# A change to a kernel

A Trainium2 kernel in raw Bass. Each change is traced through the code before it is run; then its result is given, and at the end why.

## The inputs

From the reference program:

~~~python
kernel_name = 'mk_decoder_preln_d1_seqx_r8_1b7959'
~~~

The reference program's inputs, by name, type and shape:

~~~text
x: float32 [128, 64, 128]
ctx_1024: float32 [128, 64, 128]
L0_attn_wq: float32 [128, 128]
L0_attn_bq: float32 [128]
L0_attn_wk: float32 [128, 128]
L0_attn_bk: float32 [128]
L0_attn_wv: float32 [128, 128]
L0_attn_bv: float32 [128]
L0_attn_wo: float32 [128, 128]
L0_attn_bo: float32 [128]
L0_xattn_Wq: float32 [128, 128]
L0_xattn_bq: float32 [128]
L0_xattn_Wk: float32 [128, 128]
L0_xattn_bk: float32 [128]
L0_xattn_Wv: float32 [128, 128]
L0_xattn_bv: float32 [128]
L0_xattn_Wo: float32 [128, 128]
L0_xattn_bo: float32 [128]
L0_ffn_norm_scale: float32 [128]
L0_ffn_w_router: float32 [8, 128]
L0_ffn_w_up: float32 [8, 512, 128]
L0_ffn_w_down: float32 [8, 128, 256]
~~~

## The kernel

This version passes the check below. Parts that the changes do not touch are left out, as marked.

~~~python
from contextlib import ExitStack
import math
import concourse.bass as bass
from concourse import mybir
F32, BF16 = mybir.dt.float32, mybir.dt.bfloat16
I32, U32 = mybir.dt.int32, mybir.dt.uint32
ALU = mybir.AluOpType
ACT = mybir.ActivationFunctionType
AX = mybir.AxisListType
P = 128
B, L, E, H = 128, 64, 128, 16
D = E // H
T = B * L
NT = T // P
GT = 4
NG = NT // GT
GW = GT * P
NE, HID, TOPK = 8, 256, 2
# ... lines 19 to 22 left out
XS = NXI // 2
# ... lines 24 to 29 left out
DEST, EXPERT, GATE, SLOPE, MEAN = E, E + 1, E + 3, E + 5, E + 6
# ... lines 31 to 48 left out
HALF = E // 2
def need(eng, sem, count):
    if not (isinstance(count, int) and count <= 0):
        eng.wait_ge(sem, count)
def bcast_rows(ap, rows, first, width):
    return bass.AP(ap.tensor, first, [[0, rows], [1, width]])
def build(nc, x, ctx_t, ctx_r, wqkv_p, b_all, wo, wq2, wk2, wv2t, wo2, bq2, bk2, bv2, scale, w_router, w_experts,
          tri, stri, ident, iota, dest, walk, place, late_in, out):
    with ExitStack() as ctx:
        def sb(name, shape, dt=F32):
            return ctx.enter_context(nc.sbuf_tensor(name, shape, dt))
# ... lines 60 to 67 left out
        wqkv = sb("wqkv", [P, 3 * E])
        wo_s, wq2_s, wk2_s, wv2t_s, wo2_s = (sb(n, [P, E]) for n in ("wo_s", "wq2_s", "wk2_s", "wv2t_s", "wo2_s"))
        bq2_s, bk2_s, bv2_s, scale_s = sb("bq2_s", [P, 1]), sb("bk2_s", [P, 1]), sb("bv2_s", [P, 1]), sb("scale_s", [P, 1])
        q_shift, wkk = sb("q_shift", [P, 3]), sb("wkk", [P, E + 1])
        wvo_s, bv2_wide = sb("wvo_s", [P, E]), sb("bv2_wide", [P, P])
        wr_s = sb("wr_s", [P, NE])
        w_s = sb("w_s", [P, NE * W_E])
        diag = w_s[:, 0:L * L].rearrange("p (t l) -> p t l", t=L)
        late = w_s[:, L * L:L * L + L // OCT * L].rearrange("p (t l) -> p t l", t=L // OCT)
        late_of = w_s[:, L * L + L // OCT * L:L * L + L // OCT * L + P]
        tri_s, stri_s, id_s = sb("tri_s", [P, P]), sb("stri_s", [P, P]), sb("id_s", [P, P])
        iota_s = sb("iota_s", [P, 162])
        row_of, tile_of_row, row_weight = (iota_s[:, 159 + j:160 + j] for j in range(3))
        iota2 = sb("iota2", [P, P, 2], BF16)
        tile2 = sb("tile2", [P, NT], BF16)
        walk_s = sb("walk_s", [P, (NTAB + 1) * NPAIR + 3])
        sums_of = walk_s[:, 0:NTAB * NPAIR].rearrange("p (m c) -> p m c", m=NTAB)
        pair_of = walk_s[:, NTAB * NPAIR:(NTAB + 1) * NPAIR]
        step_a, step_b, step_code = (walk_s[:, (NTAB + 1) * NPAIR + j:(NTAB + 1) * NPAIR + j + 1] for j in range(3))
# ... lines 87 to 91 left out
        ones3 = sb("ones3", [P, P], BF16)
# ... lines 93 to 95 left out
        vo_f, vo_r, vo_a, vo_b = (sb(f"vo_{n}", [3, E]) for n in ("f", "r", "a", "b"))
# ... lines 97 to 103 left out
        xh = sb("xh", [P, GT, E])
        xT = sb("xT", [P, GW])
        ex, rl = [sb(f"ex{i}", [P, 2 * E]) for i in range(2)], [sb(f"rl{i}", [P, 2 * E]) for i in range(2)]
        v8 = [sb(f"v8_{i}", [P, E]) for i in range(2)]
        qk = [sb(f"qk{i}", [P, GT, 2 * E]) for i in range(2)]
# ... lines 109 to 111 left out
        outer = [shared[:, i * D * E:(i + 1) * D * E] for i in range(GT)]
        R = sb("R", [P, (D + 1) * E])
        num = [sb(f"num{i}", [P, GT, E]) for i in range(2)]
        zq = sb("zq", [P, GT * E])
        den = sb("den", [P, GT * H])
        on = sb("on", [P, GT, E])
        oT = sb("oT", [P, GW])
# ... lines 119 to 123 left out
        x2T, k2T = sb("x2T", [P, GW]), sb("k2T", [P, GW])
        ct = [sb(f"ct{i}", [P, GW]) for i in range(2)]
# ... lines 126 to 137 left out
        xrT = sb("xrT", [P, GW])
        u_early = [qk[i // 2][:].rearrange("p t e -> p (t e)")[:, i % 2 * GW:(i % 2 + 1) * GW].rearrange("p (t e) -> p t e", t=GT)
# ... lines 140 to 144 left out
        top, first = sb("top", [P, TOPK, NT]), sb("first", [P, TOPK, NT])
# ... lines 146 to 167 left out
        class Selection:
            def __init__(self, p):
                def tile(at, width):
                    first_col = (p * (7 * NE + 2 * NPAIR) + at) * MAXB
                    return shared[:, first_col:first_col + width * MAXB].rearrange("p (m w) -> p m w", m=MAXB)
# ... lines 173 to 194 left out
        LATE += 4 * P + 4 * E
        silu = [[shared[:, LATE + k * HID:LATE + (k + 1) * HID] for k in (2 * i, 2 * i + 1)] for i in range(2)]
        hid = [[sb(f"hid{i}_{k}", [P, HID]) for k in range(2)] for i in range(2)]
        w_tile = [[ct[i][:], u[i][:].rearrange("p t e -> p (t e)")] for i in range(2)]
        eq, gt = [sb(f"eq{i}", [P, 2, TOPK]) for i in range(2)], [sb(f"gt{i}", [P, 2]) for i in range(4)]
# ... lines 200 to 209 stand in the diff
        bias_ch = sem("bias_ch")
        setup, padded = sem("setup"), sem("padded")
        x_in = sems("x_in", 2)
        ct_in = sems("ct_in", 2)
        a_st, a_mv, a_ve, a_rs, a_xh = sem("a_st"), sem("a_mv"), sem("a_ve"), sem("a_rs"), sem("a_xh")
        a_ex = sem("a_ex")
        a_mr, a_nb, c_mr, c_nb = sem("a_mr"), sem("a_nb"), sem("c_mr"), sem("c_nb")
        a_tr, a_xT, a_proj, a_pev, a_f, a_outer = (sem(n) for n in ("a_tr", "a_xT", "a_proj", "a_pev", "a_f", "a_outer"))
        b_run, b_mul, b_red = sem("b_run"), sem("b_mul"), sem("b_red")
        b_keys, b_dots = sem("b_keys"), sem("b_dots")
        c_den, c_rden, c_on, c_tr, c_oT, c_y, c_x1, c_st, c_mv, c_ve, c_rs = (
            sem(n) for n in ("c_den", "c_rden", "c_on", "c_tr", "c_oT", "c_y", "c_x1", "c_st", "c_mv", "c_ve", "c_rs"))
        d_xh, d_tr, d_xT, d_k, d_kT, d_gram, d_gd = (
            sem(n) for n in ("d_xh", "d_tr", "d_xT", "d_k", "d_kT", "d_gram", "d_gd"))
        w_mean, w_ch, kk_ch, kk_mm, kk_w = (sem(n) for n in ("w_mean", "w_ch", "kk_ch", "kk_mm", "kk_w"))
# ... lines 225 to 228 left out
        fold_wide, fold_mm, fold_w, fold_ch = (sem(n) for n in ("fold_wide", "fold_mm", "fold_w", "fold_ch"))
# ... lines 230 to 248 left out
        b_o2 = bias3[:, E:2 * E]
        b_vo = vo3[:].unsqueeze(1).broadcast_to([P, GT, E])
        def settle(eng):
            eng.sem_inc(settled, 1)
        def grp(n, i=None):
            if i is None:
                return n, n % 2, n // 2
            return 2 * i + n, n % 2, i + n // 2
        FIRST, LAST = -2, NG + 1
        def slots(eng, slot):
            for n in range(FIRST, 4):
                slot(n, None)
            with eng.Fori(2, (NG - 2) // 2) as i:
                slot(0, i)
                slot(1, i)
            for n in range(NG - 2, LAST + 1):
                slot(n, None)
        def stage(n, i, shift):
            if i is None and not 0 <= n + shift < NG:
# ... lines 268 to 273 left out
        def cross_slots(slot):
            for n in range(-1, NG + 4):
                slot(n)
        def cross_stage(n, shift):
            return grp(n + shift) if 0 <= n + shift < NG else None
        def batches_at(slots, n):
            return [(b, GT * g, GT * ng) for b, (g, ng) in enumerate(BATCHES) if slots[b] == n]
        def expert_stage(n, i, shift):
            j, m = n + shift, NXI + n + shift
            if i is None:
                return (j, m - XS, m % NX, m // NX) if -XS <= j < NT else None
            return UNROLL * i + j, UNROLL * i + m - XS, m % NX, UNROLL // NX * i + m // NX
        def items_of(i, j):
            return (1,) if i is None and j == -XS else (0, 1)
        def new_pair(j):
            return [((2 * (j + XS) + h) % NX, (2 * (j + XS) + h) // NX) for h in range(2)]
        def expert_of(load, packs, n, i, shift, h):
            at = n if i is None else UNROLL * i + n
# ... lines 292 to 306 left out
        dyn = bass.ds
        block = ctx.enter_context(nc.Block())
        @block.sync
        def _(sp):
            def x_load(i):
                for k in range(2):
                    need(sp, x_in[k], i * 16)
                    sp.dma_start(X[:, bass.ds((2 * i + k) * GT, GT), :],
                                 x[:, bass.ds((2 * i + k) * GT, GT), :]).then_inc(x_in[k], 16)
            x_load(0)
            n_w = 0
            for dst, src in ((wqkv[:], wqkv_p), (id_s[:], ident), (b_wide, bcast_rows(b_all, P, 0, 3 * E)),
                             (bias_f, bcast_rows(b_all, 3, 3 * E, NBIAS))):
                sp.dma_start(dst, src).then_inc(const_in, 16)
            for dst, src in ((wo_s[:], wo), (wq2_s[:], wq2), (wk2_s[:], wk2), (wv2t_s[:], wv2t),
                             (wo2_s[:], wo2), (bq2_s[:], bq2), (bk2_s[:], bk2), (bv2_s[:], bv2), (scale_s[:], scale),
                             (wr_s[:], w_router), (tri_s[:], tri), (stri_s[:], stri),
                             (iota_s[:], iota), (dest_s[:], dest), (walk_s[:], walk), (place_s[:], place),
                             (late_of, late_in)):
                sp.dma_start(dst, src).then_inc(w_in, 16)
                n_w += 16
            assert n_w == N_W
            with sp.Fori(1, NG // 2) as i:
                x_load(i)
            for k in range(2):
                sp.dma_start(ct[k][:], ctx_t[:, k * GW:(k + 1) * GW]).then_inc(ct_in[k], 16)
            def gram_store(g, p, r):
                sp.wait_ge(d_gd, g + 1)
                settle(sp)
                need(sp, gram_out[p], 16 * r)
                sp.dma_start(bass.AP(gram_d.tensor, g * (GT * P * 2 * L), [[2 * L, P], [P * 2 * L, GT], [1, 2 * L]]),
                             gd[p][:].rearrange("p t a b -> p t (a b)")).then_inc(gram_out[p], 16)
            def gram_and_context(i):
                for k in range(2):
                    g, p, r = grp(k, i)
                    gram_store(g, p, r)
                    sp.wait_ge(d_k, g + 1)
                    sp.dma_start(ct[p][:], ctx_t[:, bass.ds((g + 2) * GW, GW)]).then_inc(ct_in[p], 16)
            def diagonals(first, last):
                for k in range(2):
                    sp.wait_ge(gram_out[k], 16 * last // 2)
                a, n = first * 2 * GT, (last - first) * 2 * GT
                sp.dma_start(diag[a:a + n], bass.AP(gram_d.tensor, a * L * 2 * L, [[L * 2 * L, n], [2 * L + 1, L], [1, L]])
                             ).then_inc(diag_in, 16)
            for first, last in DIAG_PARTS:
                if first == 0:
                    gram_and_context(0)
                with sp.Fori(max(first // 2, 1), last // 2) as i:
                    gram_and_context(i)
                diagonals(first, last)
            def ctx_load(g, p, r):
                sp.dma_start(ct[p][:], ctx_r[:, dyn(g * GW, GW)]).then_inc(ct_in[p], 16)
            for g in (NG - 2, NG - 1):
                if g == NG - 1:
                    sp.wait_ge(d_k, NG)
                    for early in range(2):
                        ctx_load(*grp(early))
                sp.wait_ge(d_gd, g + 1)
                for h in range(2 if g < NG - 1 else 1):
                    first_b = (g - DIAG_PARTS[-1][1]) * 2 * GT + h
                    sp.dma_start(bass.AP(gram_t.tensor, first_b * PITCH, [[2 * L, L], [2 * PITCH, GT], [1, 2 * L]]),
# ... lines 368 to 370 left out
            sp.dma_start(late, bass.AP(gram_t.tensor, 0, [[PITCH // OCT, P], [2 * L + 1, L // OCT], [1, L]])
# ... lines 372 to 375 left out
            def circ_load(g, p, r):
                for h in range(2 if g >= 2 else 1):
                    src = bass.AP(prob_d.tensor, g * (GT * 2 * 2 * L) + (h * 2 * L + 1), [[1, L], [2 * 2 * L, GT], [1, L]])
                    sp.dma_start(circ[p][h * L:(h + 1) * L, :, h * L:(h + 1) * L], src).then_inc(circ_in[p], 16)
            sp.wait_ge(mean_ch, MEAN_STEPS)
            sp.dma_start(bass.AP(prob_d.tensor, 0, [[2 * L, P], [1, 2 * L]]), prob2[:].rearrange("p a l -> p (a l)")
# ... lines 382 to 386 left out
            def row_store(g):
# ... lines 388 to 392 left out
                sp.dma_start(bass.AP(xs_d.tensor, t * P * ROW, [[ROW, P], [P * ROW, GT], [1, ROW]]),
                             xs[:, t:t + GT, :]).then_inc(xs_out, 16)
            for g in range(NG - 2):
# ... lines 396 to 400 left out
                if g in LOADED:
                    own = slice(LOADED.index(g) * W_E, (LOADED.index(g) + 1) * W_E)
# ... lines 403 to 408 left out
        def _(pool):
# ... lines 410 to 412 left out
            pool.memset(ones3[:], 1.0).then_inc(setup, 1)
# ... lines 414 to 429 left out
            def features(g, p, r, k):
# ... lines 431 to 435 left out
                nc.gpsimd.tensor_tensor(qk[p][:, k, :], ex[k % 2][:], rl[k % 2][:], ALU.add).then_inc(a_f, 1)
            def outer_product(g, p, r, k):
                t = GT * g + k
                pool.wait_ge(a_f, t + 1)
                pool.wait_ge(a_pev, 3 * t + 3)
# ... lines 441 to 443 left out
                nc.gpsimd.tensor_tensor(
                    outer[k].rearrange("p (h e d) -> p h e d", h=H, e=D), vv.unsqueeze(3).broadcast_to([P, H, D, D]),
                    kk.unsqueeze(2).broadcast_to([P, H, D, D]), ALU.mult).then_inc(a_outer, 1)
            def slot(n, i):
# ... lines 448 to 450 left out
                if i is None and n == -1:
# ... lines 452 to 476 left out
            def cross_slot(n):
                e = cross_stage(n, 0)
                if e:
                    g, p, r = e
                    own = slice(GT * g, GT * g + GT)
# ... lines 482 to 495 left out
            def gather(m):
# ... lines 497 to 503 left out
                nc.gpsimd.indirect_dma_start(xg[q], None, xs_d[:, :], bass.IndirectOffsetOnAxis(ap=rows, axis=0)
                                             ).then_inc(xg_in[q], 16)
            def write_rows(j):
                q = j % NX
                pool.wait_ge(x_y, XS + j + 1)
                settle(pool)
                nc.gpsimd.indirect_dma_start(
                    out[:, :], bass.IndirectOffsetOnAxis(ap=xg[(NXI + j) % NX][:, DEST:DEST + 1].bitcast(U32), axis=0),
                    yg[q], None).then_inc(yg_out[q], 16)
            pool.wait_ge(xs_out, 16 * NG)
            pool.wait_ge(r_idx, 1)
            settle(pool)
# ... lines 516 to 519 left out
            for j in range(NT):
                if j + AHEAD < NT:
                    gather(NXI + j + AHEAD)
                write_rows(j)
            for q in range(NX):
# ... lines 525 to 542 stand in the diff
                act.wait_ge(b_dots, 2 * g + 2)
                nc.scalar.activation(den[:], den[:], ACT.Copy, bias=ATT_EPS).then_inc(c_den, 1)
            def negative_mean(g, p, mv, mv_sem, mr, mr_sem):
                act.wait_ge(mv_sem, GT * g + GT)
                nc.scalar.activation(mr[:], mv[p][:, :, 0], ACT.Copy, scale=-1.0).then_inc(mr_sem, 1)
            def norm(g, p, rs, rs_sem, mr, mr_sem, nb, nb_sem, dst, dst_sem, own=GT):
                act.wait_ge(rs_sem, g + 1)
                act.wait_ge(mr_sem, g + 1)
                for k in range(own):
                    nc.scalar.activation(nb[p][:, k:k + 1], mr[:, k:k + 1], ACT.Copy, bias=1.0, scale=rs[p][:, k:k + 1]).then_inc(nb_sem, 1)
                for k in range(own):
                    act.wait_ge(nb_sem, GT * g + k + 1)
                    nc.scalar.activation(dst[:, k, :], X[:, bass.ds(GT * g + k, 1), :].rearrange("p a b -> p (a b)"),
                                         ACT.Identity, bias=nb[p][:, k:k + 1], scale=rs[p][:, k:k + 1]).then_inc(dst_sem, 1)
            def slot(n, i):
# ... lines 558 to 564 stand in the diff
                if a1:
                    a_evac_xT(*a1)
                if d:
                    negative_mean(d[0], d[1], mv_c, c_mv, mr_c, c_mr)
                if a1:
                    a_evac_proj(*a1, 0)
                if c:
                    act.wait_ge(c_tr, c[0] + 1)
                    need(act, c_y, c[0])
                    nc.scalar.activation(oT[:], bank[5][:], ACT.Copy).then_inc(c_oT, 1)
                if a1:
                    a_evac_proj(*a1, 1)
                if d:
                    g, p, r = d
                    need(act, d_tr, g)
                    norm(g, p, rs_c, c_rs, mr_c, c_mr, nb_c, c_nb, xh2, d_xh, GT // 2 if i is None and g == NG - 1 else GT)
# ... lines 581 to 587 stand in the diff
                    a_evac_proj(*a1, 2)
                if b:
                    denominators(*b)
                if a0:
                    g, p, r = a0
                    need(act, a_tr, g)
                    negative_mean(g, p, mv_a, a_mv, mr_a, a_mr)
                    norm(g, p, rs_a, a_rs, mr_a, a_mr, nb_a, a_nb, xh, a_xh)
                if a1:
                    a_evac_proj(*a1, 3)
                if d:
# ... lines 599 to 601 left out
                    nc.scalar.activation(gd[p][:], bank[6][:, 0:GT * L].rearrange("p (t l) -> p t l", t=GT)
                                         .unsqueeze(2).broadcast_to([P, GT, 2, L]), ACT.Copy, scale=1.0 / E).then_inc(d_gd, 1)
            slots(act, slot)
            act.wait_ge(d_gd, NG)
            first_b = (NG - 1 - DIAG_PARTS[-1][1]) * 2 * GT + 1
            act.dma_start(bass.AP(gram_t.tensor, first_b * PITCH, [[2 * L, L], [2 * PITCH, GT], [1, 2 * L]]),
                          gd[(NG - 1) % 2][L:2 * L].rearrange("p t a b -> p t (a b)")).then_inc(gram_out[(NG - 1) % 2], 16)
            def copy_u(g):
# ... lines 610 to 612 left out
                nc.scalar.activation(u_of(g).rearrange("p t e -> p (t e)") if g < PRE - 2 else
                                     u[g % 2][:].rearrange("p t e -> p (t e)"), bank[g % 2][:], ACT.Copy).then_inc(e_u, 1)
# ... lines 615 to 617 left out
            nc.scalar.activation(prob[:], scores[:], ACT.Exp, bias=neg_max[:, 0:1]).then_inc(prob_e, 1)
# ... lines 619 to 622 left out
            for g in range(2):
                src = bass.AP(prob_d.tensor, g * (GT * 2 * 2 * L) + (2 * L + 1), [[1, L], [2 * 2 * L, GT], [1, L]])
                act.dma_start(circ[g][L:2 * L, :, L:2 * L], src).then_inc(circ_in[g], 16)
            copy_u(PRE - 1)
            def cross_slot(n):
# ... lines 628 to 630 left out
                if m and m[0] >= NG - 2:
                    rows_of(m[0])
                if f:
# ... lines 634 to 636 left out
                    nc.scalar.activation(xrT[:], bank[3][:], ACT.Copy).then_inc(f_xT, 1)
                if m and m[0] < NG - 2:
# ... lines 639 to 643 left out
                if n == NG + 2:
                    for g in range(NG - 2, NG):
                        clear(g)
            def rows_of(g):
                act.wait_ge(e_nb, g + 1)
                for t in range(GT * g, GT * g + GT):
                    nc.scalar.activation(xs[:, t, 0:E], X[:, t, :], ACT.Identity, bias=nb_e[:, t:t + 1],
                                         scale=rs_e[:, 0, t:t + 1]).then_inc(f_xr, 1)
            def clear(g):
# ... lines 653 to 655 left out
                nc.scalar.activation(X[:, GT * g:GT * g + GT, :].rearrange("p t e -> p (t e)"),
                                     zero[:, 0:1].broadcast_to([P, GW]), ACT.Copy).then_inc(cleared, 1)
            cross_slots(cross_slot)
            for b in range(NT // NSORT):
                act.wait_ge(o_tile, b + 1)
                need(act, o_mm, b - 1)
                nc.scalar.activation(is_row[b % 2][:, :, 0], is_tile[b % 2], ACT.Copy, scale=row_of).then_inc(o_part, 1)
            packs_act = [None, None]
            def expert_slot(n, i):
# ... lines 665 to 667 left out
                if xt:
# ... lines 669 to 673 left out
                    nc.scalar.activation(xgT[p][:, cols], bank[0][:, cols], ACT.Copy, scale=scale_s[:, 0:1]).then_inc(x_xT, 1)
                if xt and (i is not None or xt[0] >= 0):
                    j, t, q, r = xt
                    act.wait_ge(x_up, 2 * t - 2)
                    nc.scalar.activation(w_tile[n % 2][0], w_s[:, dyn(held[0] * W_E, 2 * HID)], ACT.Copy).then_inc(x_wa, 1)
                for h in range(2):
# ... lines 680 to 685 left out
                    if h == 0 and xt and (i is not None or xt[0] >= 0):
                        nc.scalar.activation(w_tile[n % 2][1][:, 0:HID], w_s[:, dyn(held[1] * W_E, HID)], ACT.Copy).then_inc(x_wa, 1)
                if own and (i is not None or own[0] >= 0):
# ... lines 689 to 691 left out
                    nc.scalar.activation(xl[p], xg[q][:, 0:E], ACT.Identity, scale=xg[q][:, SLOPE:SLOPE + 1],
                                         bias=xg[q][:, MEAN:MEAN + 1]).then_inc(x_xl, 1)
            expert_slots(act, expert_slot)
        @block.vector
        def _(dve):
            def fold_projection():
# ... lines 698 to 701 left out
                nc.vector.scalar_tensor_tensor(wqkv[:], b_wide, 1.0 / E, wqkv[:], ALU.mult, ALU.add).then_inc(w_ch, 1)
            def fold_queries():
                nc.vector.tensor_reduce(q_shift[:, 0:1], wq2_s[:], AX.X, ALU.add).then_inc(kk_ch, 1)
# ... lines 705 to 709 left out
                nc.vector.tensor_scalar(wq2_s[:], wq2_s[:], q_shift[:, 2:3], None, ALU.add).then_inc(kk_ch, 1)
            def split_biases():
                n = 0
                def step(ins):
                    nonlocal n
                    n += 1
                    ins.then_inc(bias_ch, 1)
                    dve.wait_ge(bias_ch, n)
                step(nc.vector.tensor_copy(bias_p[0][:], bias_f))
                step(nc.vector.tensor_tensor(bias_r, bias_f, bias_p[0][:], ALU.subtract))
                step(nc.vector.tensor_copy(bias_p[1][:], bias_r))
                step(nc.vector.tensor_tensor(bias_a, bias_r, bias_p[1][:], ALU.subtract))
                step(nc.vector.tensor_copy(bias_p[2][:], bias_a))
                step(nc.vector.tensor_scalar(bias_b, bias_p[0][:], id_s[0:3, 0:1], None, ALU.mult))
                step(nc.vector.scalar_tensor_tensor(bias_r, bias_p[1][:], id_s[0:3, 1:2], bias_b, ALU.mult, ALU.add))
                dve.wait_ge(padded, 2)
                step(nc.vector.scalar_tensor_tensor(bias3[0:3, :], bias_p[2][:], id_s[0:3, 2:3], bias_r, ALU.mult, ALU.add))
            def stats(g, p, st, st_sem, mv, mv_sem, seen, per_group):
                need(dve, mv_sem, GT * g)
                settle(dve)
                for k in range(GT):
                    nc.vector.bn_stats(st[:, k, :], X[:, bass.ds(GT * g + k, 1), :].rearrange("p a b -> p (a b)")
                                       ).then_inc(st_sem, 1)
            def moments(g, p, st, st_sem, mv, mv_sem, seen, per_group):
                dve.wait_ge(st_sem, GT * g + GT)
                need(dve, seen, per_group * (g - 1))
                settle(dve)
# ... lines 737 to 744 left out
                    nc.vector.bn_aggr(mv_e[:, GT * g + k, :], st_e[:, k, :]).then_inc(e_mv, 1)
            def times_q(g, p, r, k):
                t = GT * g + k
                need(dve, b_red, t)
                dve.wait_ge(b_run, t + 1)
# ... lines 750 to 756 stand in the diff
                dve.wait_ge(b_mul, t + 1)
                if k == 0:
                    need(dve, c_on, g - 1)
                nc.vector.tensor_reduce(num[p][:, k, :], R[:, 0:D * E].rearrange("p (x d) -> p x d", d=D), AX.X, ALU.add
                                        ).then_inc(b_red, 1)
# ... lines 762 to 769 stand in the diff
                nc.vector.tensor_reduce(den[:], zq[:].rearrange("p (x d) -> p x d", d=D), AX.X, ALU.add).then_inc(b_dots, 1)
            def split_fold():
                dve.wait_ge(fold_mm, 1)
                n = 0
                def step(ins):
                    nonlocal n
# ... lines 776 to 782 stand in the diff
                step(nc.vector.tensor_tensor(vo_a[:], vo_r[:], vo_p[1][:], ALU.subtract))
                step(nc.vector.tensor_copy(vo_p[2][:], vo_a[:]))
                step(nc.vector.tensor_scalar(vo_b[:], vo_p[0][:], id_s[0:3, 0:1], None, ALU.mult))
                step(nc.vector.scalar_tensor_tensor(vo_r[:], vo_p[1][:], id_s[0:3, 1:2], vo_b[:], ALU.mult, ALU.add))
# ... lines 787 to 793 stand in the diff
                need(dve, c_tr, g)
                dve.wait_ge(b_red, GT * g + GT)
                nc.vector.tensor_tensor(
                    on[:].rearrange("p t (h d) -> p (t h) d", h=H), num[p][:].rearrange("p t (h d) -> p (t h) d", h=H),
                    rden.unsqueeze(2).broadcast_to([P, GT * H, D]), ALU.mult).then_inc(c_on, 1)
            def add_attention(g, p, r):
                dve.wait_ge(c_y, g + 1)
                dve.wait_ge(a_xh, GT * g + GT)
                xg = X[:, bass.ds(GT * g, GT), :]
                nc.vector.tensor_tensor(xg, xg, bank[6][:].rearrange("p (t e) -> p t e", t=GT), ALU.add
                                        ).then_inc(c_x1, 1)
            def slot(n, i):
# ... lines 806 to 816 stand in the diff
                    dve.wait_ge(x_in[p], 16 * r + 16)
                    stats(g, p, st_a, a_st, mv_a, a_mv, a_nb, GT)
                if b:
                    sum_heads(*b, 1)
# ... lines 821 to 823 left out
                if i is None and n == FIRST:
                    fold_projection()
                    split_biases()
                if i is None and n == -1:
                    dve.wait_ge(w_in, N_W)
                    nc.vector.tensor_copy(bv2_wide[:], bv2_s[:, 0:1].broadcast_to([P, P])).then_inc(fold_wide, 1)
                    fold_queries()
                if i is None and n == NG:
                    split_fold()
                if b:
                    times_q(*b, 2)
                if c:
                    add_attention(*c)
                if b:
                    sum_heads(*b, 2)
                if c:
                    dve.wait_ge(c_x1, c[0] + 1)
                    stats(c[0], c[1], st_c, c_st, mv_c, c_mv, c_nb, GT)
                if b:
                    times_q(*b, 3)
# ... lines 844 to 850 stand in the diff
            nc.vector.tensor_copy(xs[:, :, DEST:DEST + 1].bitcast(U32), dest_s[:].unsqueeze(2)).then_inc(s_gate, 1)
            nc.vector.tensor_scalar(wr_s[:], wr_s[:], scale_s[:, 0:1], None, ALU.mult).then_inc(setup, 1)
            nc.vector.tensor_copy(stri_b[:], stri_s[:]).then_inc(setup, 1)
            nc.vector.tensor_scalar(select[:, 0:NT], iota_s[:, 0:NT], tile_of_row, row_weight, ALU.is_equal, ALU.mult).then_inc(setup, 1)
# ... lines 855 to 861 left out
            def last_rows(g, p):
                half = slice(GT // 2, GT)
# ... lines 864 to 873 left out
            last_rows(NG - 1, (NG - 1) % 2)
# ... lines 875 to 900 left out
            falling = bass.AP(prob[:].tensor, L - 1, [[L, P], [0, 2], [-1, L - 1]])
# ... lines 902 to 909 left out
            def first_choice(b, t, m):
                at, chain, sel = SEL_PICKED * (b // 2), f_sel[b % 2], selection[b % 2]
                own = slice(t, t + m)
# ... lines 913 to 920 left out
                nc.vector.tensor_reduce(first[:, 0, own], sel.cand[:, 0:m], AX.X, ALU.max).then_inc(chain, 1)
                dve.wait_ge(chain, at + 4)
                nc.vector.tensor_tensor(sel.chosen[0][:, 0:m], tiles(rev[:], m, NE), each(first[:, 0, own], m, NE), ALU.is_equal
                                        ).then_inc(chain, 1)
            def second_choice(b, t, m):
# ... lines 926 to 938 left out
                nc.vector.tensor_reduce(first[:, 1, own], sel.cand[:, 0:m], AX.X, ALU.max).then_inc(chain, 1)
# ... lines 940 to 1077 left out
            dve.wait_ge(cleared, NG)
            packs_dve = [None, None]
            def expert_slot(n, i):
                fetch, up, down = (expert_stage(n, i, k) for k in (2, 1, -1))
                if fetch and (i is not None or fetch[0] >= 0):
# ... lines 1083 to 1085 left out
                if down:
                    j, t, q, r = down
                    p, gate = (n - 1) % 2, gt[(n - 1) % 4]
                    if i is None and j < 0:
# ... lines 1090 to 1103 left out
                    else:
                        dve.wait_ge(x_xl, j + 1)
                        if i is None and j == 0:
# ... lines 1107 to 1115 left out
                        if i is not None:
# ... lines 1117 to 1122 left out
                if up:
                    j, t, q, r = up
                    p, new = (n + 1) % 2, i is None and j < 0
                    dve.wait_ge(x_tr, t + 1)
                    for h in items_of(i, j):
                        if new:
                            row, item = xg[new_pair(j)[h][0]], item_x[:, 2 * (j + XS) + h:2 * (j + XS) + h + 1]
                        else:
                            row, item = xg[q], item_r[:, dyn(j, 1), h]
                        nc.vector.scalar_tensor_tensor(eq[p][:, h, :], row[:, EXPERT:EXPERT + TOPK], item,
                                                       row[:, GATE:GATE + TOPK], ALU.is_equal, ALU.mult
                                                       ).then_inc(x_eq, 2 // len(items_of(i, j)))
                    dve.wait_ge(x_eq, 2 * t + 2)
                    own = slice(items_of(i, j)[0], 2)
# ... lines 1137 to 1144 left out
        @block.tensor
        def _(pe):
            def mm(o, l, r, start=True, stop=True):
                return nc.tensor.matmul(o, l, r, start=start, stop=stop, skip_group_check=True)
            def transposes(o, src):
# ... lines 1150 to 1193 stand in the diff
            def slot(n, i):
# ... lines 1195 to 1238 stand in the diff
                    need(pe, d_gd, g - 1)
                    if i is None and g == 0:
                        pe.wait_ge(bias_ch, 8)
                    mm(bank[6][:], ones3[:], b_o, True, False)
                    for k in range(GT):
                        last = mm(bank[6][:, k * P:(k + 1) * P], oT[:, k * P:(k + 1) * P], wo_s[:], False, k == GT - 1)
# ... lines 1245 to 1247 left out
                if d:
                    g, p, r = d
                    if i is None and g == NG - 1:
# ... lines 1251 to 1253 left out
                    if i is None and g == NG - 1:
# ... lines 1255 to 1259 left out
                if i is None and n == -1:
# ... lines 1261 to 1263 left out
                if d:
                    g = d[0]
                    pe.wait_ge(d_xT, g + 1)
                    pe.wait_ge(d_kT, g + 1)
                    if i is not None:
                        pe.wait_ge(c_x1, g + 2)
                    else:
                        pe.wait_ge(c_x1, min(g + 2, NG))
                    for k in range(GT):
                        for h in range(2):
                            cols = slice(k * P + h * L, k * P + h * L + L)
                            last = mm(bank[6][h * L:h * L + L, k * L:(k + 1) * L], k2T[:, cols], x2T[:, cols])
# ... lines 1276 to 1278 left out
            mm(bank[1][:, 0:3 * E], ones_f[:], wqkv[:]).then_inc(w_mean, 1)
            slots(pe, slot)
            def v_product(g, p, r):
                pe.wait_ge(ct_in[p], 16 * (NG // 2 + 1) + 16 * r)
                need(pe, e_u, g - 1)
                mm(bank[p][:], ones3[:], b_vo, True, False)
                for k in range(GT):
                    last = mm(bank[p][:, k * P:(k + 1) * P], ct[p][:, k * P:(k + 1) * P], wvo_s[:], False, k == GT - 1)
                last.then_inc(e_v, 1)
            pe.wait_ge(b_mul, NT)
            pe.wait_ge(fold_w, 1)
            pe.wait_ge(fold_ch, 9)
# ... lines 1291 to 1293 left out
            mm(bank[4][:, 0:L], ones_f[:], mean_early[:], True, False)
            keep_warm(7, 18)
            pe.wait_ge(mean_ch, MEAN_READY)
            mm(bank[4][:, 0:L], ones_f[:], mean_late[:], False, True).then_inc(mean_mm, 1)
            mm(bank[3][:, 0:L], late_of, mean_late[:]).then_inc(mean_mm, 1)
# ... lines 1299 to 1303 left out
            def cross_slot(n):
                v, e, f, sc = (cross_stage(n, k) for k in (1, 0, -2, -3))
                if n in (NG, NG + 1):
# ... lines 1307 to 1353 left out
            mm(bank[0][:, 0:NPAIR], ones_f[0:NPAIR, :], wide_f[0:NPAIR, 0:NPAIR]).then_inc(r_mm, 1)
            pe.wait_ge(r_ch, TILE_READY)
            mm(bank[2][:, 0:NXI], ones_f[0:NPAIR, :], wide_f[0:NPAIR, NPAIR:2 * NPAIR]).then_inc(r_mm, 1)
# ... lines 1357 to 1367 left out
            mm(bank[3][:, 0:NT + NXI], row_t, select[:]).then_inc(r_mm, 1)
            pe.wait_ge(r_ch, BEGUN_READY)
            mm(bank[4][:, 0:5 * NT], ones_f[0:NPAIR, :], begun[0:NPAIR].rearrange("p m j -> p (m j)")).then_inc(r_mm, 1)
            keep_warm(5, 4)
            pe.wait_ge(r_ch, MASK_READY)
            nc.tensor.transpose(bank[6][:, 0:P], new_mask[:], id_s[:]).then_inc(r_mm, 1)
# ... lines 1374 to 1395 left out
            def expert_slot(n, i):
# ... lines 1397 to 1415 left out
                if down:
# ... lines 1417 to 1419 left out
                    for h in items_of(i, j):
                        pe.wait_ge(x_h, 2 * t + h + 1)
                        for k in range(2):
                            last = mm(bank[6 + p][:, h * P:(h + 1) * P], hid[p][h][:, k * P:(k + 1) * P],
# ... lines 1424 to 1437 left out
    for last, now in zip(walk, walk[1:]):
# ... lines 1439 to 1444 left out
PAIR_AT, HELD, FRESH = pair_walk()
# ... lines 1446 to 1456 left out
_NAMES = ("x", "ctx_t", "ctx_r", "wqkv_p", "b_all", "wo", "wq2", "wk2", "wv2t", "wo2", "bq2", "bk2", "bv2", "scale",
          "w_router", "w_experts", "tri", "stri", "ident", "iota", "dest", "walk", "place", "late_in")
def _arrays(**v):
    import numpy as np
    f = np.ascontiguousarray
    a = {k: np.asarray(w) for k, w in v.items()}
    s, t = np.arange(P)[:, None], np.arange(P)[None, :]
    iota = np.zeros((P, 162), np.float32)
    iota[:, :159] = np.arange(159)
    iota[:, 159] = np.arange(P)
    iota[:, 160] = np.arange(P) % NT
    iota[:, 161] = np.where(np.arange(P) < NT, 1, P)
    p, c = np.arange(P)[:, None], np.arange(NPAIR)[None, :]
    before = np.zeros((NPAIR + 1, NPAIR))
# ... lines 1471 to 1474 left out
    walk, place = np.zeros((P, NTAB + 1, NPAIR)), np.zeros((P, 2 * NT + NXI))
    steps = np.zeros((P, 3))
    for k, pair in enumerate(PAIR_AT):
        last = [before[ends(k - 1, h)] if k else 0 for h in range(2)]
        walk[k] = [before[k], before[ends(k, 0)] - last[0], before[ends(k, 1)] - last[1],
                   before[ends(k, FRESH[k])] if k else before[0], np.arange(NPAIR) == pair]
        step = [a - b for a, b in zip(HELD[k], HELD[k - 1] if k else [0, 0])]
        steps[k] = [step[0], step[1], step[0] + NE * step[1]]
    place[:, 0:NT] = P * np.arange(NT)
    place[:, NT:2 * NT] = P * np.arange(NT) + p
    place[:, 2 * NT:] = np.array(NEW_EXPERT) + 1
    return {
        "dest": (p * NT + np.arange(NT)[None, :]).astype(np.uint32),
        "walk": np.concatenate([walk.reshape(P, -1), steps], axis=1).astype(np.float32),
        "place": place.astype(np.float32),
# ... lines 1490 to 1497 stand in the diff
        "wo2": a["L0_xattn_Wo"], "bq2": a["L0_xattn_bq"].reshape(P, 1), "bk2": a["L0_xattn_bk"].reshape(P, 1),
        "scale": a["L0_ffn_norm_scale"].reshape(P, 1), "w_router": f(a["L0_ffn_w_router"].T),
        "w_experts": np.concatenate([
            a["L0_ffn_w_up"].transpose(2, 0, 1).reshape(E, NE, 2 * HID),
            a["L0_ffn_w_down"].reshape(NE, E, 2, P).transpose(3, 0, 2, 1).reshape(P, NE, 2 * E)], axis=2).reshape(P, NE * W_E),
        "tri": ((s <= t) & (s // L == t // L)).astype(np.float32),
        "stri": (s < t).astype(np.float32),
        "ident": np.eye(P, dtype=np.float32),
        "iota": iota,
        "late_in": (t == EARLY_B + s // OCT).astype(np.float32),
    }
def kernel(**inputs):
    import numpy as _np
# ... lines 1511 to 1520 left out
    got = r.results[0]["out_x"]
    return _np.ascontiguousarray(got.reshape(P, NT, E).transpose(1, 0, 2)).reshape(B, L, E)
~~~

## The check

Each version is built for the chip and then run in the instruction-level simulator with its race detector on. The run must end, and the outputs must be finite and agree with the reference within bounds. A version can fail by a data race, a semaphore race, a deadlock, NaN or inf, wrong values, a read of memory that it has not written, or a refusal by the build. The simulator fills memory that was never written with NaN and refuses most reads of bytes that still belong to an earlier tile.

## Change 1, to the kernel above

~~~diff
--- before.py
+++ after.py
@@ -200,10 +200,10 @@
         y0 = sb("y0", [P, E])
         def psum(name, banks=1):
             return ctx.enter_context(nc.psum_tensor(name, [P, banks * 512], F32))
-        bank = [psum("bank0"), psum("bank1")]
-        run = psum("run", 2)
-        bank += [run[:, i * 512:(i + 1) * 512] for i in range(2)] + [psum(f"bank{i}") for i in range(4, 8)]
-        rden = bank[4][:, 0:GT * H]
+        run = [psum("run0", 2), psum("run1", 2)]
+        bank = [run[0][:, 0:512], psum("bank1"), run[1][:, 0:512], run[1][:, 512:1024], psum("bank4"), psum("bank5"),
+                psum("bank6"), run[0][:, 512:1024]]
+        rden = bank[6][:, 0:GT * H]
         settled = sem("settled")
         const_in = sem("const_in")
         w_in = sem("w_in")
@@ -525,18 +525,19 @@
                 pool.wait_ge(yg_out[q], 16 * NT // NX)
         @block.scalar
         def _(act):
+            v_halves = bass.AP(bank[1][:].tensor, 0, [[512, P], [HALF + 2 * E, 2], [1, HALF]])
             def a_evac_xT(g, p, r):
                 act.wait_ge(a_tr, g + 1)
                 need(act, a_proj, GT * g)
-                nc.scalar.activation(xT[:], bank[0][:], ACT.Copy).then_inc(a_xT, 1)
+                nc.scalar.activation(xT[:], bank[5][:], ACT.Copy).then_inc(a_xT, 1)
             def a_evac_proj(g, p, r, k):
                 t = GT * g + k
                 act.wait_ge(a_proj, t + 1)
                 need(act, a_f, t - 1)
-                nc.scalar.activation(ex[k % 2][:], bank[1][:, 0:2 * E], ACT.Relu, scale=-1.0).then_inc(a_pev, 1)
-                nc.scalar.activation(rl[k % 2][:], bank[1][:, 0:2 * E], ACT.Relu).then_inc(a_pev, 1)
+                nc.scalar.activation(ex[k % 2][:], bank[1][:, HALF:HALF + 2 * E], ACT.Relu, scale=-1.0).then_inc(a_pev, 1)
+                nc.scalar.activation(rl[k % 2][:], bank[1][:, HALF:HALF + 2 * E], ACT.Relu).then_inc(a_pev, 1)
                 need(act, a_outer, t - 1)
-                nc.scalar.activation(v8[k % 2][:], bank[1][:, 2 * E:3 * E], ACT.Copy).then_inc(a_pev, 1)
+                nc.scalar.activation(v8[k % 2][:].rearrange("p (c x) -> p c x", c=2), v_halves, ACT.Copy).then_inc(a_pev, 1)
                 act.wait_ge(a_pev, 3 * t + 1)
                 nc.scalar.activation(ex[k % 2][:], ex[k % 2][:], ACT.Exp, scale=-1.0).then_inc(a_ex, 1)
             def denominators(g, p, r):
@@ -558,7 +559,7 @@
                 a0, a1, b, c, d = (stage(n, i, s) for s in (2, 1, 0, -1, -2))
                 if i is None and n == 1:
                     act.wait_ge(kk_mm, 1)
-                    nc.scalar.activation(wkk[:], bank[7][:, 0:E + 1], ACT.Copy).then_inc(kk_w, 1)
+                    nc.scalar.activation(wkk[:], bank[6][:, 0:E + 1], ACT.Copy).then_inc(kk_w, 1)
                 if i is None and n == NG:
                     act.wait_ge(fold_mm, 1)
                     nc.scalar.activation(wvo_s[:], bank[1][:, 0:E], ACT.Copy).then_inc(fold_w, 1)
@@ -581,7 +582,7 @@
                 if d:
                     act.wait_ge(d_k, d[0] + 1)
                     need(act, d_gram, d[0])
-                    nc.scalar.activation(k2T[:], bank[7][:], ACT.Identity, bias=wkk[:, E:E + 1]).then_inc(d_kT, 1)
+                    nc.scalar.activation(k2T[:], bank[4][:], ACT.Identity, bias=wkk[:, E:E + 1]).then_inc(d_kT, 1)
                     act.wait_ge(d_tr, d[0] + 1)
                     nc.scalar.activation(x2T[:], bank[5][:], ACT.Copy).then_inc(d_xT, 1)
                 if a1:
@@ -750,7 +751,7 @@
                 qq = qk[p][:, k, 0:E].rearrange("p (h d) -> p h d", h=H)
                 nc.vector.tensor_tensor(
                     R[:, 0:D * E].rearrange("p (h e d) -> p h e d", h=H, e=D),
-                    run[:].rearrange("p (h e d) -> p h e d", h=H, e=D),
+                    run[k % 2][:].rearrange("p (h e d) -> p h e d", h=H, e=D),
                     qq.unsqueeze(2).broadcast_to([P, H, D, D]), ALU.mult).then_inc(b_mul, 1)
             def sum_heads(g, p, r, k):
                 t = GT * g + k
@@ -762,8 +763,8 @@
             def key_dots(g, p, r):
                 dve.wait_ge(b_keys, g + 1)
                 nc.vector.tensor_tensor(
-                    zq[:].rearrange("p (k b x) -> p b k x", k=GT, b=2), bank[4][:].rearrange("p (b k x) -> p b k x", b=2, k=GT),
-                    qk[p][:, :, 0:E].rearrange("p k (b x) -> p b k x", b=2), ALU.mult).then_inc(b_dots, 1)
+                    zq[:].rearrange("p (k c x) -> p c k x", k=GT, c=2), bank[4][:].rearrange("p (c k x) -> p c k x", c=2, k=GT),
+                    qk[p][:, :, 0:E].rearrange("p k (c x) -> p c k x", c=2), ALU.mult).then_inc(b_dots, 1)
             def sum_dots(g, p, r):
                 dve.wait_ge(b_dots, 2 * g + 1)
                 need(dve, c_rden, g)
@@ -776,7 +777,7 @@
                     n += 1
                     ins.then_inc(fold_ch, 1)
                     dve.wait_ge(fold_ch, n)
-                step(nc.vector.tensor_copy(vo_f[:], bank[0][0:3, 0:E]))
+                step(nc.vector.tensor_copy(vo_f[:], bank[4][0:3, 0:E]))
                 step(nc.vector.tensor_copy(vo_p[0][:], vo_f[:]))
                 step(nc.vector.tensor_tensor(vo_r[:], vo_f[:], vo_p[0][:], ALU.subtract))
                 step(nc.vector.tensor_copy(vo_p[1][:], vo_r[:]))
@@ -787,7 +788,8 @@
                 step(nc.vector.scalar_tensor_tensor(vo3[0:3, :], vo_p[2][:], id_s[0:3, 2:3], vo_r[:], ALU.mult, ALU.add))
             def inverses(g, p, r):
                 dve.wait_ge(c_den, g + 1)
-                need(dve, c_on, g)
+                need(dve, d_gd, g - 1)
+                need(dve, c_x1, g)
                 nc.vector.reciprocal(rden, den[:]).then_inc(c_rden, 1)
             def quotients(g, p, r):
                 dve.wait_ge(c_rden, g + 1)
@@ -806,11 +808,16 @@
                 a0, a1, b, c = (stage(n, i, s) for s in (2, 1, 0, -1))
                 if b:
                     times_q(*b, 0)
+                    sum_heads(*b, 0)
+                if c:
+                    if i is None and c[0] == 0:
+                        dve.wait_ge(kk_w, 1)
+                    inverses(*c)
+                if b:
+                    times_q(*b, 1)
                 if c:
                     quotients(*c)
                 if b:
-                    sum_heads(*b, 0)
-                    times_q(*b, 1)
                     key_dots(*b)
                 if a0:
                     g, p, r = a0
@@ -844,7 +851,6 @@
                 if c:
                     moments(c[0], c[1], st_c, c_st, mv_c, c_mv, c_nb, GT)
                 if b:
-                    inverses(*b)
                     sum_heads(*b, 3)
             slots(dve, slot)
             dve.wait_ge(w_in, N_W)
@@ -1150,44 +1156,32 @@
                 for k in range(GT):
                     last = nc.tensor.transpose(o[:, k * P:(k + 1) * P], src[:, k, :], id_s[:])
                 return last
-            def turn_quotients():
-                settle(pe)
-                for k in range(GT):
-                    for b in range(2):
-                        for c in range(2):
-                            own = slice(c * HALF, c * HALF + HALF)
-                            last = mm(bank[5][own, k * P + b * HALF:k * P + b * HALF + HALF],
-                                      on[own, k, b * HALF:b * HALF + HALF], id_s[own, own])
-                return last
+            def swapped(tile, first, width):
+                return bass.AP(tile[:].tensor, first + L, [[width, P], [-L, 2], [1, L]])
             def running_sums(g, p, r, k):
                 t = GT * g + k
                 pe.wait_ge(a_outer, t + 1)
-                need(pe, b_mul, t)
+                need(pe, b_mul, t - 1)
                 settle(pe)
-                for b in range(2):
-                    for c in range(2):
-                        own = slice(b * L, b * L + L)
-                        last = mm(run[c * L:c * L + L, b * 512:b * 512 + 512], tri_s[own, own], outer[k][own, c * 512:c * 512 + 512])
+                for c in range(2):
+                    for row in range(2):
+                        own, to = slice(row * L, row * L + L), (row + c) % 2 * L
+                        last = mm(run[k % 2][to:to + L, c * 512:c * 512 + 512], tri_s[own, own],
+                                  outer[k][own, c * 512:c * 512 + 512])
                 last.then_inc(b_run, 1)
             def key_sums(g, p, r):
                 pe.wait_ge(a_f, GT * g + GT)
-                need(pe, c_on, g)
-                for b in range(2):
-                    for c in range(2):
-                        last = mm(bank[4][c * L:c * L + L, b * GT * HALF:(b + 1) * GT * HALF], tri_s[:, b * L:b * L + L],
-                                  qk[p][:, :, E + c * HALF:E + c * HALF + HALF])
-                last.then_inc(b_keys, 1)
+                need(pe, b_dots, 2 * g - 1)
+                need(pe, d_kT, g - 2)
+                mm(bank[4][:, 0:GT * HALF], tri_s[:], qk[p][:, :, E:E + HALF])
+                mm(bank[4][:, GT * HALF:2 * GT * HALF], swapped(tri_s, 0, P), qk[p][:, :, E + HALF:2 * E]).then_inc(b_keys, 1)
             def project(g, p, r, k):
                 t = GT * g + k
                 if k == 0:
                     pe.wait_ge(a_xT, g + 1)
                 need(pe, a_pev, 3 * t)
-                mm(bank[1][:, E:3 * E], xT[:, k * P:(k + 1) * P], wqkv[:, E:3 * E])
-                for b in range(2):
-                    for c in range(2):
-                        last = mm(bank[1][c * L:c * L + L, b * HALF:b * HALF + HALF], xT[:, k * P + b * L:k * P + b * L + L],
-                                  wqkv[:, c * HALF:c * HALF + HALF])
-                last.then_inc(a_proj, 1)
+                mm(bank[1][:, 0:2 * E], xT[:, k * P:(k + 1) * P], wqkv[:, 0:2 * E])
+                mm(bank[1][:, 2 * E:3 * E], swapped(xT, k * P, GW), wqkv[:, 2 * E:3 * E]).then_inc(a_proj, 1)
             def keep_warm(of, times):
                 for _ in range(times):
                     mm(bank[of][:], ones3[:], ones3[:].unsqueeze(1).broadcast_to([P, 512 // P, P]))
@@ -1195,44 +1189,55 @@
                 a1, b, c, d = (stage(n, i, s) for s in (1, 0, -1, -2))
                 if i is None and n == 0:
                     pe.wait_ge(kk_ch, 4)
-                    mm(bank[7][:, 0:E], wk2_s[:], wq2_s[:])
-                    mm(bank[7][:, E:E + 1], wq2_s[:], bk2_s[:]).then_inc(kk_mm, 1)
+                    mm(bank[6][:, 0:E], wk2_s[:], wq2_s[:])
+                    mm(bank[6][:, E:E + 1], wq2_s[:], bk2_s[:]).then_inc(kk_mm, 1)
                 if i is None and n == NG:
                     pe.wait_ge(a_pev, 3 * NT)
                     pe.wait_ge(fold_wide, 1)
                     mm(bank[1][:, 0:E], wv2t_s[:], wo2_s[:])
-                    mm(bank[0][:, 0:E], ones3[:], b_o2, True, False)
-                    mm(bank[0][:, 0:E], bv2_wide[:], wo2_s[:], False, True).then_inc(fold_mm, 1)
+                    pe.wait_ge(b_dots, 2 * NG - 1)
+                    mm(bank[4][:, 0:E], ones3[:], b_o2, True, False)
+                    mm(bank[4][:, 0:E], bv2_wide[:], wo2_s[:], False, True).then_inc(fold_mm, 1)
                 if a1:
                     pe.wait_ge(a_xh, GT * a1[0] + GT)
                     need(pe, a_xT, a1[0])
-                    transposes(bank[0], xh).then_inc(a_tr, 1)
+                    need(pe, d_xT, a1[0] - 3)
+                    transposes(bank[5], xh).then_inc(a_tr, 1)
                 if b:
                     running_sums(*b, 1)
-                    key_sums(*b)
                 if a1:
                     if i is None and a1[0] == 0:
                         pe.wait_ge(w_ch, 2)
                     project(*a1, 0)
-                if d:
-                    g, p, r = d
-                    pe.wait_ge(ct_in[p], 16 * r + 16)
-                    need(pe, d_kT, g)
-                    if i is None and g == 0:
-                        pe.wait_ge(kk_w, 1)
-                    mm(bank[7][:], wkk[:, 0:E], ct[p][:]).then_inc(d_k, 1)
+                if b:
+                    key_sums(*b)
                 if a1:
                     project(*a1, 1)
                 if i is None and n == NG:
                     pe.wait_ge(b_mul, NT)
                     keep_warm(2, 10)
                 if c:
+                    if a1:
+                        pe.wait_ge(a_xT, a1[0] + 1)
                     pe.wait_ge(c_on, c[0] + 1)
-                    turn_quotients().then_inc(c_tr, 1)
+                    transposes(bank[5], on).then_inc(c_tr, 1)
                 if i is None and n == NG:
                     keep_warm(2, 2)
                 if b:
                     running_sums(*b, 2)
+                if d:
+                    g, p, r = d
+                    pe.wait_ge(ct_in[p], 16 * r + 16)
+                    need(pe, d_kT, g)
+                    if i is None:
+                        need(pe, b_dots, 2 * min(g + 2, NG - 1) + 1)
+                    else:
+                        pe.wait_ge(b_dots, 2 * (g + 2) + 1)
+                    if i is None and g == 0:
+                        pe.wait_ge(kk_w, 1)
+                    if i is None and n == NG:
+                        pe.wait_ge(fold_ch, 1)
+                    mm(bank[4][:], wkk[:, 0:E], ct[p][:]).then_inc(d_k, 1)
                 if c:
                     g = c[0]
                     pe.wait_ge(c_oT, g + 1)
@@ -1490,8 +1495,8 @@
         "x": f(a["x"].reshape(NT, P, E).transpose(1, 0, 2)),
         "ctx_t": f(a["ctx_1024"].reshape(T, E).T),
         "ctx_r": f(a["ctx_1024"][:, ::-1].reshape(T, E).T),
-        "wqkv_p": np.concatenate([a["L0_attn_wq"], a["L0_attn_wk"], a["L0_attn_wv"]], axis=1),
-        "b_all": np.concatenate([a["L0_attn_bq"], a["L0_attn_bk"], a["L0_attn_bv"], a["L0_attn_bo"],
+        "wqkv_p": np.concatenate([a["L0_attn_wv"][:, :HALF], a["L0_attn_wq"], a["L0_attn_wk"], a["L0_attn_wv"][:, HALF:]], axis=1),
+        "b_all": np.concatenate([a["L0_attn_bv"][:HALF], a["L0_attn_bq"], a["L0_attn_bk"], a["L0_attn_bv"][HALF:], a["L0_attn_bo"],
                                  a["L0_xattn_bo"]]),
         "bv2": a["L0_xattn_bv"].reshape(P, 1),
         "wo": a["L0_attn_wo"], "wq2": f(a["L0_xattn_Wq"].T), "wk2": f(a["L0_xattn_Wk"].T), "wv2t": f(a["L0_xattn_Wv"].T),
~~~

### Trace

1. Hunks in order.
   - PSUM: `run` becomes two 2-bank tensors. `bank[0]`/`bank[7]` are the halves of `run[0]`, `bank[2]`/`bank[3]` those of `run[1]`. `rden` moves from bank 4 to bank 6.
   - ACT: xT is evacuated from bank 5; projection columns shift by HALF; `v_halves` is new; wkk comes from bank 6 and k2T from bank 4.
   - DVE: `run[k % 2]`, `key_dots` relabelled, the fold reads bank 4, `inverses` gets new waits and moves from `inverses(*b)` to `inverses(*c)`, and the slot is reordered.
   - PE: `turn_quotients` is replaced by `transposes`; `swapped` is new; `running_sums`, `key_sums` and `project` are rewritten; the kk, fold, d_k and a_tr banks and waits change.
   - Host: `wqkv_p` and `b_all` are reordered.

2. Space and names. Tensors are run0 (2), run1 (2), bank1, bank4, bank5, bank6: 8 banks, exactly PSUM. The list has indices 0 to 7. Slices of `run` were indexed as banks before as well.

3. Layout. H=16, D=8, HALF=64. The columns of wqkv are now v-lo 0:64, q 64:192, k 192:320, v-hi 320:384. ACT reads q and k at `HALF:HALF + 2 * E` = 64:320. `v_halves` starts at 0 and 64+256=320, 64 wide each, row 512: v-lo and v-hi. `b_all` has the same order, and the bo tail still begins at 3E. This matches.

4. Swapped rows. `project` writes columns 0:256 in natural order, and 256:384 with stationary columns `first + L, [-L,2]`, so rows 64..127 come before 0..63. Thus k-lo and v-lo are natural, and k-hi and v-hi are swapped. q, at 64:192, is wholly natural. In `outer` the c=1 half has swapped rows, and `to = (row + c) % 2 * L` sends them back: row 0, c=1 goes to partitions 64:128. `tri_s[own, own]` is the same triangle for both blocks. So run is natural.

5. `key_sums`, c=1: output m sums `tri[s, swap(m)]` times k-hi row s, which holds token swap(s). Output m is therefore token m's prefix. The c=0 half is natural. The bank 4 layout (c k x) is what `key_dots` reads, 256 columns each. With q natural, `on` is natural, so plain `transposes(bank[5], on)` is right.

6. Is the swapped access legal? It stays inside one tile: for xT, k=3, offset 384+64 up to 511, then 384 to 447; dim 0 steps one row (GW, or P for tri_s). Later dims are element steps along the partition, as the Trainium skill's SBUF page requires. It is a 3-D stationary operand of 128 columns. The Trainium skill gives a column-step range only for fast weight load, with negative steps included; fp32 does not use that. Some doubt remains about how the builder takes a 3-D `lhsT`, which no printed line settles.

7. Do two row tiles in one bank collide? In `running_sums`, bank c now receives row tiles 0 and 64. Their outputs for one c are partitions 0:64 and 64:128, disjoint quadrants. The Trainium skill's PSUM page measures the row-tile collision within one bank × quadrant, while quoting AWS's broader caution about one bank. Removed `turn_quotients` wrote bank 5 from both row tiles on disjoint halves in the same way. The four outputs occupy four distinct bank/half regions, so no `first_mm` erases a live sum.

8. Run double buffer. `need(pe, b_mul, t - 1)`: at t=2 it needs 1, so t=0's read of `run[0]` is over. At t=63 it needs 62, so t=61 is done, the previous user of run[1]. Closed. After the slots, bank 0/7/2 uses sit behind `pe.wait_ge(b_mul, NT)`, as does `keep_warm(2, 10)`.

9. Bank 5 has users a, c, d. In slot n: the a transposes (group n+1) wait `a_xT`≥n+1 and `d_xT`≥n-2, the latter covering group n-3 from slot n-1; slot n-1's c evacuation was waited as `c_oT` by the y matmul. The c transposes wait `a_xT`≥n+2. When a1 is gone (n=15), the previous slot's gram had waited `d_xT`. The d transposes follow y in PE order, after `c_oT`. Closed.

10. Bank 4. `key_sums(n)`: `b_dots`≥2n-1 means `key_dots(n-1)` is done; `d_kT`≥n-2 means group n-3 is evacuated. d_k(n-2) waits `b_dots`≥2n+1, meaning `key_dots(n)`. At n=16 the fold waits 2·16-1=31; d_k of group 13 was evacuated, since slot 15's gram waited `d_kT`≥14. d_k of group 14 waits `min(16,15)` giving 31, and `fold_ch`≥1, which is the copy of bank 4. At n=17, PE order plus `need(pe, d_kT, 15)` covers it. Closed.

11. Bank 6. `inverses(g)` runs in slot g+1, with `d_gd`≥g-1 (gram of g-2 evacuated) and `c_x1`≥g (y of g-1 consumed). For g=0 it waits `kk_w`, ACT's read of kk's bank 6 result, issued first in ACT slot 1. y(g) follows `c_on` through `c_oT`, so rden has been read. gram(n-2) waits `c_x1`≥n. Could the next `inverses` meet gram? Its `d_gd` wait excludes that.

12. Other tiles. `den`: `inverses(g)` precedes `sum_dots(g+1)`, which needs `c_rden`≥g+1. `zq`: `inverses` waited `c_den`, hence the earlier sum. `num[p]`: `need(dve, c_on, g - 1)` at k=0 protects the same parity; `quotients(g-1)` reads the other. `on`: `need(dve, c_tr, g)`.

13. Is there a cycle in slot 8? PE: a_tr(9), rs(8,1), project(9,0), key_sums(8), project(9,1), then `c_on`≥8. DVE: times_q(8,0), inverses(7) wanting `d_gd`≥6 and `c_den`≥8 from ACT slot 7, times_q(8,1) fed by rs(8,1), quotients(7), key_dots(8) fed by key_sums. PE then transposes; ACT evacuates oT after evac 0, which needs `a_outer`≥35 from Pool. d_k(6) wants `b_dots`≥17, which key_dots(8) supplies ahead of any DVE wait on y. y follows. No backward edge in the printed lines.
   The position of `running_sums(*,0)`, of `running_sums(*,3)` and of projections 2 and 3 is in lines left out.

14. Slot 16: PE's fold precedes `c_on`≥16; DVE does inverses(15) and quotients(15), then `split_fold` waits `fold_mm`, already issued. PE's d_k wants `fold_ch`≥1, given before DVE's `add_attention` waits for `c_y`. ACT's first wait, `fold_mm`, needs only `b_dots`≥31, `a_pev` and `fold_wide`. No cycle. First trips: `need` drops nonpositive integers; inside Fori i≥2 keeps every count positive.

15. Weighing. Algebra, bank reuse and wait order all close. The riskiest new access is `rden` in bank 6 beside gram and y, closed by `need(dve, d_gd, g - 1)` with `need(dve, c_x1, g)`. Residual risks, in order: the builder's view of the 3-D reversed stationary operand, then waits in unseen lines. The forecast is that the version passes.

Verdict before the run: it passes the check (chance of passing: 80 in 100).

### Result

The version was refused by the build.

~~~text
AssertionError: matmul: the stationary operand (lhsT) lowers to [[512, 128], [-64, 2], [1, 64]], which must be a [K, M] pattern with exactly one free dimension (got 3 dims including the partition dim); slice or rearrange lhsT so its free dims merge (the compiler back end: "RHS AP can only have one free dimension")
  line 260, in slots: slot(n, None)
  line 1211, in slot: project(*a1, 0)
  line 1184, in project: mm(bank[1][:, 2 * E:3 * E], swapped(xT, k * P, GW), wqkv[:, 2 * E:3 * E]).then_inc(a_proj, 1)
  line 1154, in mm: return nc.tensor.matmul(o, l, r, start=start, stop=stop, skip_group_check=True)
~~~

## Trying a fix

The build stops at the stationary operand, the fault that step 6 left open as a doubt. `swapped(xT, k * P, GW)` gives `[[512, 128], [-64, 2], [1, 64]]`: 512 is `GW`, 128 is `P`, and -64 is `-L`. From offset `k * P + L` it reads 64 columns, steps back 64 and reads 64 more. A run of step 1 that jumps back cannot merge into one free dimension, and the message requires exactly one. The changed line in `project` set it off. The new line in `key_sums` passes `swapped(tri_s, 0, P)`, which has the same shape and would be refused next. A repair has to put the swapped rows in the same output partitions from stationary operands with one free dimension. Two 64-column slices, each written to the opposite 64 output partitions, supply this and leave the layout, the counts and the readers alone. Reordering `xT` itself would disturb the natural columns.

~~~diff
--- before.py
+++ after.py
@@ -1157,6 +1157,8 @@
                     last = nc.tensor.transpose(o[:, k * P:(k + 1) * P], src[:, k, :], id_s[:])
                 return last
-            def swapped(tile, first, width):
-                return bass.AP(tile[:].tensor, first + L, [[width, P], [-L, 2], [1, L]])
+            def mm_swapped(o, l, r):
+                for h in range(2):
+                    last = mm(o[h * L:h * L + L, :], l[:, (1 - h) * L:(2 - h) * L], r)
+                return last
             def running_sums(g, p, r, k):
                 t = GT * g + k
@@ -1175,5 +1177,5 @@
                 need(pe, d_kT, g - 2)
                 mm(bank[4][:, 0:GT * HALF], tri_s[:], qk[p][:, :, E:E + HALF])
-                mm(bank[4][:, GT * HALF:2 * GT * HALF], swapped(tri_s, 0, P), qk[p][:, :, E + HALF:2 * E]).then_inc(b_keys, 1)
+                mm_swapped(bank[4][:, GT * HALF:2 * GT * HALF], tri_s[:, 0:P], qk[p][:, :, E + HALF:2 * E]).then_inc(b_keys, 1)
             def project(g, p, r, k):
                 t = GT * g + k
@@ -1182,5 +1184,5 @@
                 need(pe, a_pev, 3 * t)
                 mm(bank[1][:, 0:2 * E], xT[:, k * P:(k + 1) * P], wqkv[:, 0:2 * E])
-                mm(bank[1][:, 2 * E:3 * E], swapped(xT, k * P, GW), wqkv[:, 2 * E:3 * E]).then_inc(a_proj, 1)
+                mm_swapped(bank[1][:, 2 * E:3 * E], xT[:, k * P:(k + 1) * P], wqkv[:, 2 * E:3 * E]).then_inc(a_proj, 1)
             def keep_warm(of, times):
                 for _ in range(times):
~~~

Each stationary operand is now a contiguous 64-column slice, the form that the old `project` and `key_sums` already built. Output partitions 0 to 63 take columns 64 to 127, and the other half the reverse, so the values are those intended. The semaphore increment stays on the last matmul, once per call. Both matmuls start groups that nothing accumulates onto. The remaining risk is a second fault hidden by the refusal: `v_halves`, the moved banks, or waits in left-out lines. Chance of passing: 76 in 100.

The patched version passed the check.

The run confirms that the 64-column slices build in `project` and `key_sums`, and that outputs, waits and bank moves satisfy the check; no chip ran the version. The patch cures the fault at both printed uses of `swapped`. It gives up the single matmul for the swapped half at each place, and issues two. The run tested the two places together, neither alone.

## Why change 1 failed

The rule comes from the message: a stationary operand may have only one free dimension. In a plain matmul (no `perf_mode`), two free dims like those of `swapped` pass only when they merge, which needs an outer step equal to the inner step times its count, here 64. The -64 in `swapped` rules that out. Before the change, `project` and `key_sums` cut plain column slices of `xT` and `tri_s`, each with one free dim.

On a chip. The build refuses this version, so no program exists and nothing reaches a chip.

The trace in hindsight. Step 6 went wrong. It counted the dims correctly, "a 3-D stationary operand of 128 columns", then left legality as "Some doubt remains about how the builder takes a 3-D `lhsT`", and step 15 forecast a pass all the same. It tested bounds and the SBUF page's partition rule, which concern where elements lie, not how many free dims a stationary operand may have.

The printed code offered a hint, though no proof. The removed lines sliced `tri_s[:, b * L:b * L + L]` and `xT[:, k * P + b * L:k * P + b * L + L]` for each half, while moving operands such as `qk[p][:, :, E:E + HALF]` have more dims. The old slices also served to give each matmul 64 output partitions, so the contrast did not prove the rule. With a step of -64 that cannot merge with `[1, 64]`, it was a reason to lower the forecast; the message settles the rule.

The swap algebra of steps 4 and 5 is kept by the patched version. Step 7's row tiles in one bank also remain in that version, which passed the check.

To carry over. When a change hands a matmul a hand-built stationary pattern, write out its [step, count] list and check that the dims after the partition dim merge into one. A half-swap with steps -64 and 1 does not; two matmuls on plain column slices, as in the patch, are one way to get the same rows.
